# A change to a kernel

A Trainium2 kernel in raw Bass. Each change is traced through the code before it is run; then its result is given, and at the end why.

## The inputs

From the reference program:

~~~python
kernel_name = 'mk_vit_tower_d1_tok_img768_r4_45f281'
~~~

The reference program's inputs, by name, type and shape:

~~~text
x: float32 [32, 3, 64, 64]
L0_tok_W: float32 [192, 768]
L0_tok_b: float32 [192]
L0_attn_W_in: float32 [192, 768]
L0_attn_b_in: float32 [768]
L0_attn_conv_w: float32 [384, 1, 4]
L0_attn_conv_b: float32 [384]
L0_attn_W_x: float32 [384, 32]
L0_attn_b_x: float32 [32]
L0_attn_W_dt: float32 [384, 384]
L0_attn_b_dt: float32 [384]
L0_attn_W_out: float32 [384, 192]
L0_attn_b_out: float32 [192]
L0_ffn_ln1_w: float32 [192]
L0_ffn_ln1_b: float32 [192]
L0_ffn_ln2_w: float32 [192]
L0_ffn_ln2_b: float32 [192]
L0_ffn_attn_qkv_w: float32 [192, 576]
L0_ffn_attn_qkv_b: float32 [576]
L0_ffn_attn_proj_w: float32 [192, 192]
L0_ffn_attn_proj_b: float32 [192]
L0_ffn_w_g: float32 [192, 8]
L0_ffn_exp_fc_w: float32 [8, 192, 768]
L0_ffn_exp_fc_b: float32 [8, 1, 768]
L0_ffn_exp_proj_w: float32 [8, 768, 192]
L0_ffn_exp_proj_b: float32 [8, 1, 192]
~~~

## The kernel

This version passes the check below. Parts that the changes do not touch are left out, as marked.

~~~python
from contextlib import ExitStack
import numpy as np
import concourse.bass as bass
from concourse import mybir
from concourse.alu_op_type import AluOpType as ALU
F32 = mybir.dt.float32
BF16 = mybir.dt.bfloat16
I32 = mybir.dt.int32
ACT = mybir.ActivationFunctionType
AX_X = mybir.AxisListType.X
P = 128
B, T = 32, 16
N = B * T
NT = N // P
BT = P // T
D = 192
HALF = D // 2
PIX = 768
KP = PIX // P
PIECES = 6
INNER = 384
KI = INNER // P
S = 8
SS = S * S
TAPS = 4
HEADS, DH = 12, 16
HH = HEADS // 2
PAIR = 2 * DH
PAIRS = HALF // PAIR
U = 2
UB, UN = B // U, N // U
UT = NT // U
IP = P // PAIR
E, TOPK = 8, 2
CAP = 160
# ... lines 36 to 38 left out
QUAD = 4
REST = CAP - P
assert REST * QUAD == P
HB = 5
F = 768
KF = F // P
J = TOPK * NT
EPS = 1e-5
NEG = -1.0e30
ZERO = 256
WIN = INNER + S
PP_BIN, PP_CW, PP_CB, PP_FCB = 0, KI, KI + KI * TAPS, 2 * KI + KI * TAPS
PP_W = PP_FCB + E * KF
QP_L1W, QP_L1B, QP_L2W, QP_L2B, QP_QB, QP_KB, QP_W = 0, 2, 4, 6, 8, 10, 12
SP_DT, SP_C, SP_Z, SP_W = 0, 1, 2, 3
C_ID, C_TRI, C_ONE = 0, P, 2 * P
C_CM = 3 * P
C_TOKEN = C_CM + T
C_SLOT = C_TOKEN + NT * E * 3
C_BF = C_SLOT + CAP
C_HM = C_BF
C_BM = C_HM + 2
C_CHOICE = C_BM + 2
C_HALF = C_CHOICE + J * E
C_HOLE = C_HALF + NT
C_NHOLE = C_HOLE + E + E // QUAD
C_W = C_NHOLE + E + E // QUAD
PARTS = 3
NOWHERE = 1000.0
OUTPUTS = []
for e in range(E):
    OUTPUTS.append((e, e))
    if e % QUAD == QUAD - 1:
        OUTPUTS.append((e - QUAD + 1, e))
SENT = len(OUTPUTS) - 2
WARM = (6, 20, 4, 8, 2, 20, 4, 12, 6, 3, 7, 4, 6, 6, 0)
IDLE0, IDLE1 = (5, 19, 27), (0, 7, 15, 23, 27)
O_BANK = ((7, 0, 3, 4), (1, 2, 5, 6))
H2_BANK = (5, 6, 7, 0)
PT_BANK = (5, 6, 6, 5)
X1_BANK = (7, 0, 3, 4)
def constants():
    c = np.zeros((P, C_W), np.float32)
    p = np.arange(P)
    c[:, C_ID:C_ID + P] = np.eye(P)
# ... lines 84 to 94 left out
    c[:, C_CHOICE:C_CHOICE + J * E] = np.tile(np.arange(E), J)
# ... lines 96 to 100 left out
def vit_block(nc, patches, tok_w, w_in, w_z, w_state, w_out, qkv_w, proj_w, gate_w, fc_w, pj_w,
              pp, qp, sp_par, rows, pj_b, consts, out):
    ctx = ExitStack()
    with ctx:
        def sb(name, shape, dt=F32):
            return ctx.enter_context(nc.sbuf_tensor(name, shape, dt))
        def sem(name):
            return ctx.enter_context(nc.semaphore(name))
        choice_out = nc.dram_tensor("choice_out", (J * P + SENT * P, D), F32).ap()
        bank = [ctx.enter_context(nc.psum_tensor(f"bank{i}", [P, 512], F32)) for i in range(8)]
        cst = sb("cst", [P, C_W])
        cstb = sb("cstb", [P, C_BF], BF16)
        ppt = sb("ppt", [P, PP_W])
        qpt = sb("qpt", [HALF, QP_W])
# ... lines 115 to 119 left out
        win = sb("win", [HALF, 2, INNER])
# ... lines 121 to 123 left out
        qkvw = sb("qkvw", [HALF, 2, 3 * D])
# ... lines 125 to 130 left out
        h2 = sb("h2", [P, NT, D])
        xh = sb("xh", [P, NT, D])
        xp = sb("xp", [P, NT, D])
        x1 = sb("x1", [P, NT, D])
        st = sb("st", [P, NT, 6])
        mv = sb("mv", [P, NT, 2])
        ve = sb("ve", [P, 2 * NT])
        rstd = sb("rstd", [P, 2 * NT])
        xT = sb("xT", [HALF, 2, N])
# ... lines 140 to 190 left out
        ident = cst[:, C_ID:C_ID + P]
# ... lines 192 to 201 left out
        tok_acc, ln_T, xz_acc, st_acc, ssm_acc, qk_acc, v_acc, s_acc, p_T, o_acc, x1_acc = (sem(n) for n in (
            "tok_acc", "ln_T", "xz_acc", "st_acc", "ssm_acc", "qk_acc", "v_acc", "s_acc", "p_T", "o_acc", "x1_acc"))
        lg_acc, pos_acc, xb_acc, fc_acc, pj_acc = (sem(n) for n in ("lg_acc", "pos_acc", "xb_acc", "fc_acc", "pj_acc"))
        ln_ready, xT_act, xT_dve, conv_in, conv_out, xc_ready, small_ready = (sem(n) for n in (
            "ln_ready", "xT_act", "xT_dve", "conv_in", "conv_out", "xc_ready", "small_ready"))
# ... lines 207 to 211 left out
        xpb_ready, h2_ready, base_ready, gap_ready, wgt_ready, hotb_ready, put_ready, oh_ready = (sem(n) for n in (
            "xpb_ready", "h2_ready", "base_ready", "gap_ready", "wgt_ready", "hotb_ready", "put_ready",
            "oh_ready"))
# ... lines 215 to 221 left out
        x1_ready, put_sum, stats_ready = sem("x1_ready"), sem("put_sum"), sem("stats_ready")
        var_ready, rstd_ready = sem("var_ready"), sem("rstd_ready")
        def pT(t):
            return bank[PT_BANK[t]][:, 0:D].rearrange("p (h q) -> p h q", h=HEADS)
        block = ctx.enter_context(nc.Block())
        @block.sync
        def _(sync):
            for i in range(PIECES):
                k = slice(i * KP // PIECES, (i + 1) * KP // PIECES)
                sync.dma_start(pat[:, k, :], patches[:, k, :]).then_inc(in_tok[i], 16)
            sync.dma_start(win[:], w_in).then_inc(in_ssm, 16)
            sync.dma_start(winz[:], w_z).then_inc(in_ssm, 16)
            sync.dma_start(wst[:], w_state).then_inc(in_ssm, 16)
            sync.dma_start(wout[:], w_out).then_inc(in_ssm, 16)
            sync.dma_start(qkvw[:], qkv_w).then_inc(in_attn, 16)
            sync.dma_start(projw[:], proj_w).then_inc(in_attn, 16)
            sync.dma_start(gatew[:], gate_w).then_inc(in_attn, 16)
# ... lines 239 to 254 left out
            for t in range(NT):
                sync.wait_ge(res_ready, t + 1)
                sync.dma_start(out[t * P:(t + 1) * P, :], h2[:, t, :]).then_inc(stored, 16)
            sync.wait_ge(stored, 16 * NT)
        @block.gpsimd
        def _(pool):
            steps = [0]
            def step(ins):
                steps[0] += 1
                ins.then_inc(pool_step, 1)
                pool.wait_ge(pool_step, steps[0])
            def rstd_of(n):
                pool.wait_ge(var_ready, n)
                nc.gpsimd.tensor_tensor(rstd[:, 0:NT], ve[:, 0:NT], cst[:, C_HALF:C_HALF + NT],
                                        ALU.pow).then_inc(rstd_ready, 1)
            pool.wait_ge(in_cst, 16)
            rstd_of(1)
            pool.wait_ge(in_rows, 16)
            pool.wait_ge(ln_ready, NT)
            nc.gpsimd.tensor_tensor(h[:], h[:], row[:, 1:2, :].to_broadcast([P, NT, D]), ALU.add).then_inc(hb_ready, 1)
            rstd_of(2)
            step(nc.gpsimd.tensor_tensor(rstd[:, NT:2 * NT], ve[:, NT:2 * NT], cst[:, C_HALF:C_HALF + NT], ALU.pow))
            pool.wait_ge(h2_ready, NT)
            for t in range(NT):
                ins = nc.gpsimd.tensor_scalar(xp[:, t, :], h2[:, t, :], mv[:, t, 0:1], rstd[:, NT + t:NT + t + 1],
                                              ALU.subtract, ALU.mult)
            step(ins)
            nc.gpsimd.tensor_tensor(xp[:], xp[:], row[:, 3:4, :].to_broadcast([P, NT, D]), ALU.add).then_inc(xpb_ready, 1)
            rstd_of(3)
            pool.wait_ge(part_act, 1)
            nc.gpsimd.tensor_tensor(left, xh[:], parts[:, 0, :, :], ALU.subtract).then_inc(part_pool, 1)
            pool.wait_ge(part_act, 2)
            pool.wait_ge(part_pool, 1)
            nc.gpsimd.tensor_tensor(parts[:, 2, :, :], left, parts[:, 1, :, :], ALU.subtract).then_inc(part_pool, 1)
            nc.gpsimd.tensor_tensor(h2[:], h2[:], x1[:], ALU.add).then_inc(base_ready, 1)
            pool.wait_ge(zero_rows, 16)
            for n in range(SENT):
                pool.wait_ge(put_ready, n + 1)
                pool.wait_ge(y_ready, n + 1)
                nc.gpsimd.indirect_dma_start(
                    out=choice_out, out_offset=bass.IndirectOffsetOnAxis(ap=put[:, n:n + 1], axis=0),
                    in_=y_rows[:, n, :], in_offset=None).then_inc(scattered, 16)
        @block.scalar
        def _(act):
            for i in range(PIECES):
                k = slice(i * KP // PIECES, (i + 1) * KP // PIECES)
                act.dma_start(tokw[:, k, :], tok_w[:, k, :]).then_inc(in_tok[i], 16)
            act.dma_start(cst[:], consts).then_inc(in_cst, 16)
            act.dma_start(ppt[:], pp).then_inc(in_small, 16)
            act.dma_start(qpt[:], qp).then_inc(in_small, 16)
            act.dma_start(spt[:], sp_par).then_inc(in_small, 16)
            act.dma_start(row[:], rows.partition_broadcast(P)).then_inc(in_rows, 16)
            act.wait_ge(zeros_ready, 1)
            nc.scalar.activation(sz[:, 0:1], zeros[0:SS, 0:1], ACT.Silu)
            act.wait_ge(in_cst, 16)
            nc.scalar.activation(cstb[:], cst[:, 0:C_BF], ACT.Copy).then_inc(cstb_ready, 1)
            act.wait_ge(ln_T, 1)
            nc.scalar.activation(xT[:, 0, :], bank[4][0:HALF, :], ACT.Copy).then_inc(xT_act, 1)
            act.wait_ge(bcw_ready, 1)
            for m in range(KI):
                act.wait_ge(xz_acc, m + 1)
                nc.scalar.activation(conv[:, 0, m, :], bank[(6 + m) % 8][:], ACT.Identity,
                                     bias=ppt[:, PP_BIN + m:PP_BIN + m + 1]).then_inc(conv_in, 1)
                own = PP_CW + m * TAPS + TAPS - 1
                nc.scalar.activation(conv[:, 1, m, :], bank[(6 + m) % 8][:], ACT.Identity, scale=ppt[:, own:own + 1],
                                     bias=bcw[:, m:m + 1]).then_inc(conv_in, 1)
            act.wait_ge(xz_acc, KI + 1)
            for m in range(KI):
                act.wait_ge(conv_out, m + 1)
                nc.scalar.activation(xc[:, m, :], conv[:, 1, m, :], ACT.Silu,
                                     bias=ppt[:, PP_CB + m:PP_CB + m + 1]).then_inc(xc_ready, 1)
                if m == 0:
                    nc.scalar.activation(sz[:], bank[1][0:SS, :], ACT.Silu, bias=spt[0:SS, SP_Z:SP_Z + 1]).then_inc(
                        sz_ready, 1)
            act.wait_ge(xrep_acc, 1)
            nc.scalar.activation(xrep[SS:2 * SS, :], bank[3][SS:2 * SS, :], ACT.Copy).then_inc(xrep_ready, 1)
            act.wait_ge(st_acc, 1)
            act.wait_ge(small_ready, 2)
            nc.scalar.activation(decay[:], bank[2][0:SS, :], ACT.Sigmoid, scale=-1.0, bias=ndtb[:]).then_inc(decay_ready, 1)
            for t in range(NT):
                act.wait_ge(ssm_acc, t + 1)
                act.wait_ge(stats_ready, t + 1)
                nc.scalar.activation(h2[:, t, :], bank[H2_BANK[t]][:, 0:D], ACT.Copy).then_inc(h2_ready, 1)
            act.wait_ge(ln_T, 3)
            nc.scalar.activation(xT[:, 0, :], bank[1][0:HALF, :], ACT.Identity, scale=qpt[:, QP_L1W:QP_L1W + 1],
                                 bias=qpt[:, QP_L1B:QP_L1B + 1]).then_inc(xT_act, 1)
            act.wait_ge(qk_acc, 1)
            act.wait_ge(small_ready, 2)
            for a in range(2):
                nc.scalar.activation(qx[:, 0, :, a, :], bank[3][0:HALF, :].rearrange("p (b q) -> p b q", b=B),
                                     ACT.Identity, scale=hmask[:, a:a + 1], bias=qbm[:, a:a + 1]).then_inc(qx_act, 1)
            act.wait_ge(qk_acc, 4)
            nc.scalar.activation(kT[:, 1, :], bank[6][0:HALF, :], ACT.Identity,
                                 bias=qpt[:, QP_KB + 1:QP_KB + 2]).then_inc(kT_act, 1)
            def spread_probabilities(t):
                act.wait_ge(p_T, t + 1)
                for a in range(2):
                    nc.scalar.activation(px[:, t, :, a, :], pT(t), ACT.Copy, scale=bmask[:, a:a + 1]).then_inc(
                        px_act, 1)
            def outputs_of_even_heads(u):
                act.wait_ge(o_acc, u + 1)
                for i in range(IP):
                    nc.scalar.activation(o_half[:, u, i, :], bank[O_BANK[u][i]][0:HALF, 0:P], ACT.Copy,
                                         scale=bmask[0:HALF, 0:1]).then_inc(o_ready, 1)
            act.wait_ge(shifted, 1)
            nc.scalar.activation(prob[:, 0, :], prob[:, 0, :], ACT.Exp).then_inc(exp_ready, 1)
            for t in range(NT // U):
                spread_probabilities(t)
            act.wait_ge(shifted, 2)
            nc.scalar.activation(prob[:, 1, :], prob[:, 1, :], ACT.Exp).then_inc(exp_ready, 1)
            outputs_of_even_heads(0)
            spread_probabilities(NT - 1)
            outputs_of_even_heads(1)
            act.wait_ge(ln_T, 5)
            nc.scalar.activation(xT[:, 0, :], bank[1][0:HALF, :], ACT.Identity, scale=qpt[:, QP_L2W:QP_L2W + 1],
                                 bias=qpt[:, QP_L2B:QP_L2B + 1]).then_inc(xT_act, 1)
            act.wait_ge(ln_ready, 3 * NT)
            nc.scalar.activation(parts[:, 0, :, :], xh[:], ACT.Copy).then_inc(part_act, 1)
            act.wait_ge(part_pool, 1)
            nc.scalar.activation(parts[:, 1, :, :], left, ACT.Copy).then_inc(part_act, 1)
            act.wait_ge(gap_ready, 1)
            for k in range(TOPK):
                nc.scalar.activation(wgt[:, k * NT:(k + 1) * NT], gap[:], ACT.Sigmoid,
                                     scale=(1.0, -1.0)[k]).then_inc(wgt_ready, 1)
            for e in range(E):
                for m in range(2):
# ... lines 381 to 385 left out
                    for n in range(KF // 2):
                        f = m * KF // 2 + n
                        nc.scalar.activation(
                            hid[:, e % HB, f, :], bank[2 * (e % 2) + m][:, n * CAP:(n + 1) * CAP], ACT.Gelu,
                            bias=ppt[:, PP_FCB + e * KF + f:PP_FCB + e * KF + f + 1]).then_inc(hid_ready, 1)
        @block.tensor
        def _(pe):
            mm = nc.tensor.matmul
            def keep_warm(to, n):
                for _ in range(n):
                    mm(to[:], zeros_b[:, 0:P], zeros_b[:], start=True, stop=True)
            def transpose_halves(to, src, signal, ready):
                for c in range(2):
                    for t in range(NT):
                        if c == 0:
                            ready(t)
                        ins = nc.tensor.transpose(to[c][0:HALF, t * P:(t + 1) * P], src[:, t, c * HALF:(c + 1) * HALF],
                                                  ident)
                    ins.then_inc(signal, 1)
            def normalised(n):
                return lambda t: pe.wait_ge(ln_ready, n * NT + t + 1)
            pe.wait_ge(zeros_ready, 1)
            keep_warm(bank[7], WARM[0])
            for i in range(PIECES - 2):
                pe.wait_ge(in_tok[i], 32)
                for t in range(NT):
                    mm(bank[t][:, 0:D], pat[:, i, t * P:(t + 1) * P], tokw[:, i, :], start=(i == 0), stop=False)
            pe.wait_ge(in_tok[PIECES - 2], 32)
            pe.wait_ge(in_tok[PIECES - 1], 32)
            for t in range(NT):
                for i in (PIECES - 2, PIECES - 1):
                    ins = mm(bank[t][:, 0:D], pat[:, i, t * P:(t + 1) * P], tokw[:, i, :],
                             start=False, stop=(i == PIECES - 1))
                ins.then_inc(tok_acc, 1)
            pe.wait_ge(in_cst, 16)
            keep_warm(bank[7], WARM[1])
            transpose_halves((bank[4], bank[5]), xh, ln_T, normalised(0))
            pe.wait_ge(in_ssm, 64)
            keep_warm(bank[3], WARM[2])
            pe.wait_ge(xT_act, 1)
            pe.wait_ge(xT_dve, 1)
            for m in range(KI):
                for c in range(2):
                    ins = mm(bank[(6 + m) % 8][:], win[:, c, m * P:(m + 1) * P], xT[:, c, :], start=(c == 0), stop=(c == 1))
                ins.then_inc(xz_acc, 1)
            for c in range(2):
                ins = mm(bank[1][0:SS, :], winz[:, c, :], xT[:, c, :], start=(c == 0), stop=(c == 1))
            ins.then_inc(xz_acc, 1)
            keep_warm(bank[3], WARM[3])
            for k in range(KI):
# ... lines 436 to 442 left out
                if k in (0, KI - 1):
                    ins.then_inc((xrep_acc, None, c_acc)[k], 1)
            pe.wait_ge(hb_ready, 1)
            for t in range(NT):
                mm(bank[H2_BANK[t]][:, 0:D], ident, h[:, t, :], start=True, stop=False)
            keep_warm(bank[1], WARM[4])
            pe.wait_ge(g_ready, 1)
            for t in range(NT):
                mm(bank[H2_BANK[t]][:, 0:D], cz[:, t * P:(t + 1) * P], wout[:], start=False, stop=True).then_inc(ssm_acc, 1)
            keep_warm(bank[3], WARM[5])
            transpose_halves((bank[1], bank[2]), xh, ln_T, normalised(1))
            keep_warm(bank[3], WARM[6])
            pe.wait_ge(in_attn, 48)
            pe.wait_ge(xT_act, 2)
            pe.wait_ge(xT_dve, 2)
            def query_or_key(kind, c, k):
                at = kind * D + c * HALF
                ins = mm(bank[3 + 2 * kind + c][0:HALF, :], qkvw[:, k, at:at + HALF], xT[:, k, :],
                         start=(k == 0), stop=(k == 1))
                if k == 1:
                    ins.then_inc(qk_acc, 1)
            def values(t):
                for k in range(2):
                    ins = mm(bank[(7, 0)[t // 2]][:, (t % 2) * D:(t % 2 + 1) * D], xT[:, k, t * P:(t + 1) * P],
                             qkvw[:, k, 2 * D:3 * D], start=(k == 0), stop=(k == 1))
                ins.then_inc(v_acc, 1)
            def scores(c, b):
                u, at = b // UB, c * UN + b % UB * T
                for i in range(PAIRS):
                    r = slice(i * PAIR, (i + 1) * PAIR)
                    ins = mm(bank[1 + u][r, at:at + T], qx[r, c, b, :, :].rearrange("p h q -> p (h q)"),
                             kT[r, c, b * T:(b + 1) * T], start=False, stop=(c == 1 and b % UB == UB - 1),
                             skip_group_check=True, tile_position=(i * PAIR, i * PAIR))
                if c == 1 and b % UB == UB - 1:
                    ins.then_inc(s_acc, 1)
            for kind in range(2):
                for k in range(2):
                    query_or_key(kind, 0, k)
            pe.wait_ge(cstb_ready, 1)
            for u in range(U):
                mm(bank[1 + u][0:HALF, :], cstb[0:HALF, C_ID:C_ID + HALF],
                   cstb[0:HALF, C_CM:C_CM + T].unsqueeze(1).to_broadcast([HALF, B, T]), start=True, stop=False,
                   skip_group_check=True)
            values(0)
# ... lines 487 to 503 left out
            def transpose_probabilities(u):
                pe.wait_ge(prob_ready, u + 1)
                for t in range(u * UT, (u + 1) * UT):
                    for c in range(2):
                        at = c * UN + t % UT * P
                        ins = nc.tensor.transpose(bank[PT_BANK[t]][:, c * HALF:(c + 1) * HALF], prob[:, u, at:at + P],
                                                  ident[0:HALF, 0:HALF])
                    ins.then_inc(p_T, 1)
            def attend(u):
                for t in range(u * UT, (u + 1) * UT):
                    if t == NT - 2:
                        pe.wait_ge(px_dve, 1)
                    else:
                        pe.wait_ge(px_act, 2 * min(t + 1, NT - 1))
                for t in range(u * UT, (u + 1) * UT):
                    for pair in range(HEADS // 2):
                        c, g = pair // PAIRS, pair % PAIRS
                        for i in range(IP):
                            r = slice(i * PAIR, (i + 1) * PAIR)
                            if (pair, i) == (HEADS // 4, 0):
                                keep_warm(bank[(6, 3)[u]], WARM[14])
                            ins = mm(bank[O_BANK[u][i]][g * PAIR:(g + 1) * PAIR, 0:2 * P].rearrange(
                                         "p (h k n) -> p h k n", h=2, k=2 * UT)[:, :, t % UT * 2 + c, :],
                                     v[r, t, pair * PAIR:(pair + 1) * PAIR],
                                     px[r, t, 2 * pair:2 * pair + 2, :, :].rearrange("p h a q -> p h (a q)"),
                                     start=True, stop=True, tile_position=(i * PAIR, g * PAIR))
                ins.then_inc(o_acc, 1)
            def project_attention(u):
                pe.wait_ge(oT_ready, IP * (u + 1))
                for t in range(u * UT, (u + 1) * UT):
                    for k in range(2):
                        ins = mm(bank[X1_BANK[t]][:, 0:D], oT[:, 2 * t + k, :, :].rearrange("p i n -> p (i n)"), projw[:, k, :],
                                 start=(k == 0), stop=(k == 1))
                    ins.then_inc(x1_acc, 1)
# ... lines 538 to 542 left out
            keep_warm(bank[6], WARM[12])
            transpose_probabilities(1)
            project_attention(0)
            keep_warm(bank[1], WARM[13])
            attend(1)
            project_attention(1)
            keep_warm(bank[5], WARM[7])
            transpose_halves((bank[1], bank[2]), xh, ln_T, normalised(2))
            pe.wait_ge(xT_act, 3)
            pe.wait_ge(xT_dve, 3)
            for t in range(NT):
                for k in range(2):
                    for j in range(QUAD):
                        at = t * P + j * REST
                        ins = mm(bank[3][j * REST:(j + 1) * REST, t * E:(t + 1) * E], xT[:, k, at:at + REST],
                                 gatew[:, k, :], start=(k == 0), stop=(k == 1), tile_position=(0, j * REST))
            ins.then_inc(lg_acc, 1)
            keep_warm(bank[4], WARM[8])
# ... lines 561 to 602 left out
            def hidden(e):
                pe.wait_ge(xbT_ready, 2 * (e + 1))
                pe.wait_ge(in_fc[e], 16)
                if e >= 2:
                    pe.wait_ge(hid_ready, KF * (e - 1))
                for f in range(KF):
                    to = bank[2 * (e % 2) + f // (KF // 2)][:, f % (KF // 2) * CAP:(f % (KF // 2) + 1) * CAP]
                    for c in range(2):
                        ins = mm(to, fcw[:, e, c, f * P:(f + 1) * P], xbT[:, e % 2, c, :], start=(c == 0), stop=(c == 1))
                    if f % (KF // 2) == KF // 2 - 1:
                        ins.then_inc(fc_acc, 1)
# ... lines 614 to 650 left out
        def _(dve):
            V = nc.vector
            steps, sums = [0], [0]
            def step(ins):
                steps[0] += 1
                ins.then_inc(dve_step, 1)
                dve.wait_ge(dve_step, steps[0])
            norms = [0]
            def layer_norm(src, to, both=False, added=None, summed=None, copied=None):
                for t in range(NT):
                    if added:
                        added(t)
                    ins = V.bn_stats(st[:, t, :], summed(t) if summed else src[:, t, :])
                    if summed:
                        ins.then_inc(stats_ready, 1)
                if not summed:
                    step(ins)
                else:
                    dve.wait_ge(stats_ready, NT)
                for t in range(NT):
                    ins = V.bn_aggr(mv[:, t, :], st[:, t, :])
                step(ins)
                if both:
                    V.tensor_scalar(ve[:, 0:NT], mv[:, :, 1], 1.0 + EPS, EPS * EPS, ALU.mult, ALU.add)
                    V.tensor_scalar(ve[:, NT:2 * NT], mv[:, :, 1], EPS, None, ALU.add).then_inc(var_ready, 1)
                else:
                    V.tensor_scalar(ve[:, 0:NT], mv[:, :, 1], EPS, None, ALU.add).then_inc(var_ready, 1)
                norms[0] += 1
                if copied:
                    copied()
                dve.wait_ge(rstd_ready, norms[0])
                for t in range(NT):
                    V.tensor_scalar(to[:, t, :], src[:, t, :], mv[:, t, 0:1], rstd[:, t:t + 1],
                                    ALU.subtract, ALU.mult).then_inc(ln_ready, 1)
            V.memset(zeros[:], 0.0).then_inc(zeros_ready, 1)
            dve.wait_ge(in_rows, 16)
            def add_b(t):
                dve.wait_ge(tok_acc, t + 1)
                V.tensor_tensor(h[:, t, :], bank[t][:, 0:D], row[:, 0, :], ALU.add).then_inc(h_ready, 1)
                dve.wait_ge(h_ready, t + 1)
            layer_norm(h, xh, added=add_b)
            dve.wait_ge(in_small, 48)
            dve.wait_ge(in_cst, 16)
            V.tensor_scalar(ndtb[:], spt[0:SS, SP_DT:SP_DT + 1], -1.0, None, ALU.mult).then_inc(small_ready, 1)
            cw = ppt[:, PP_CW:PP_CW + KI * TAPS].rearrange("p (m s) -> p m s", m=KI)[:, :, TAPS - 1]
            V.tensor_tensor(bcw[:], ppt[:, PP_BIN:PP_BIN + KI], cw, ALU.mult).then_inc(bcw_ready, 1)
            dve.wait_ge(ln_T, 2)
            V.tensor_copy(xT[:, 1, :], bank[5][0:HALF, :]).then_inc(xT_dve, 1)
            V.tensor_scalar(qbm[:], hmask, qpt[:, QP_QB:QP_QB + 1], None, ALU.mult).then_inc(small_ready, 1)
            for m in range(KI):
                dve.wait_ge(conv_in, 2 * (m + 1))
                tap = PP_CW + m * TAPS
                xv = conv[:, 0, m, :].rearrange("p (b t) -> p b t", b=B)
                sv = conv[:, 1, m, :].rearrange("p (b t) -> p b t", b=B)
# ... lines 705 to 715 left out
            step(V.memset(decay[:].rearrange("p (b t) -> p b t", b=B)[:, :, 0:1], 0.0))
            step(V.tensor_tensor_scan(hs, decay[:], bx[:], 0.0, ALU.mult, ALU.add))
            dve.wait_ge(c_acc, 1)
            dve.wait_ge(sz_ready, 1)
            step(V.scalar_tensor_tensor(cz[:], bank[3][0:SS, :], spt[0:SS, SP_C:SP_C + 1], sz[:], ALU.add, ALU.mult))
            V.tensor_tensor(cz[:], hs, cz[:], ALU.mult).then_inc(g_ready, 1)
            layer_norm(h2, xh, both=True, added=lambda t: dve.wait_ge(ssm_acc, t + 1),
                       summed=lambda t: bank[H2_BANK[t]][:, 0:D], copied=lambda: dve.wait_ge(h2_ready, NT))
            dve.wait_ge(ln_T, 4)
            V.tensor_scalar(xT[:, 1, :], bank[2][0:HALF, :], qpt[:, QP_L1W + 1:QP_L1W + 2], qpt[:, QP_L1B + 1:QP_L1B + 2],
                            ALU.mult, ALU.add).then_inc(xT_dve, 1)
            dve.wait_ge(qk_acc, 2)
            V.tensor_scalar(kT[:, 0, :], bank[5][0:HALF, :], qpt[:, QP_KB:QP_KB + 1], None, ALU.add).then_inc(kT_dve, 1)
            dve.wait_ge(qk_acc, 3)
            for a in range(2):
                V.tensor_scalar(qx[:, 1, :, a, :], bank[4][0:HALF, :].rearrange("p (b q) -> p b q", b=B),
                                qpt[:, QP_QB + 1:QP_QB + 2], hmask[:, a:a + 1], ALU.add, ALU.mult).then_inc(qx_dve, 1)
            def copy_values(g):
                dve.wait_ge(v_acc, 2 * g + 2)
                V.tensor_tensor(v[:, 2 * g:2 * g + 2, :], bank[(7, 0)[g]][:, 0:2 * D].rearrange(
                    "p (t d) -> p t d", t=2), row[:, 2:3, :].to_broadcast([P, 2, D]), ALU.add).then_inc(v_ready, 1)
            def shift(u):
                dve.wait_ge(s_acc, u + 1)
                scores = bank[1 + u][0:HALF, :].rearrange("p (b k) -> p b k", k=T)
                step(V.tensor_reduce(top_score[:], scores, AX_X, ALU.max))
                V.tensor_tensor(prob[:, u, :].rearrange("p (b k) -> p b k", k=T), scores,
                                top_score[:].unsqueeze(2).to_broadcast([HALF, 2 * UB, T]), ALU.subtract).then_inc(
                                    shifted, 1)
            def normalise(u):
                dve.wait_ge(exp_ready, u + 1)
                weights = prob[:, u, :].rearrange("p (b k) -> p b k", k=T)
                step(V.tensor_reduce(total[:, u, :], weights, AX_X, ALU.add))
                step(V.reciprocal(total[:, u, :], total[:, u, :]))
                V.tensor_tensor(weights, weights, total[:, u, :].unsqueeze(2).to_broadcast([HALF, 2 * UB, T]),
                                ALU.mult).then_inc(prob_ready, 1)
            def outputs_of_odd_heads(u):
                for i in range(IP):
                    dve.wait_ge(o_ready, IP * u + i + 1)
                    V.scalar_tensor_tensor(oT[:, u * 2 * UT:(u + 1) * 2 * UT, i, :],
                                           bank[O_BANK[u][i]][0:HALF, P:2 * P].rearrange("p (k n) -> p k n", k=2 * UT),
                                           bmask[0:HALF, 1:2],
                                           o_half[:, u, i, :].rearrange("p (k n) -> p k n", k=2 * UT), ALU.mult, ALU.add).then_inc(oT_ready, 1)
            copy_values(0)
            shift(0)
# ... lines 760 to 764 left out
            dve.wait_ge(p_T, NT - 1)
            V.tensor_tensor(px[:, NT - 2, :, :, :],
                            pT(NT - 2).unsqueeze(2).to_broadcast([P, HEADS, 2, T]),
                            bmask.unsqueeze(1).unsqueeze(3).to_broadcast([P, HEADS, 2, T]), ALU.mult).then_inc(px_dve, 1)
            dve.wait_ge(xpb_ready, 1)
            def add_attention(t):
                if t == UT:
                    outputs_of_odd_heads(1)
                dve.wait_ge(x1_acc, t + 1)
                V.tensor_tensor(x1[:, t, :], bank[X1_BANK[t]][:, 0:D], xp[:, t, :], ALU.add).then_inc(x1_ready, 1)
                dve.wait_ge(x1_ready, t + 1)
            layer_norm(x1, xh, added=add_attention)
            dve.wait_ge(ln_T, 6)
            V.tensor_scalar(xT[:, 1, :], bank[2][0:HALF, :], qpt[:, QP_L2W + 1:QP_L2W + 2], qpt[:, QP_L2B + 1:QP_L2B + 2],
                            ALU.mult, ALU.add).then_inc(xT_dve, 1)
            dve.wait_ge(lg_acc, 1)
            for t in range(NT):
                ins = V.max(top[:, t, :], bank[3][:, t * E:(t + 1) * E])
            step(ins)
            for t in range(NT):
                ins = V.max_index(chosen[:, t, :], top[:, t, :], bank[3][:, t * E:(t + 1) * E])
# ... lines 786 to 790 left out
            ins.then_inc(hotb_ready, 1)
            V.tensor_tensor(gap[:], top[:, :, 0], top[:, :, 1], ALU.subtract).then_inc(gap_ready, 1)
            dve.wait_ge(hotb_ready, 1)
            V.scalar_tensor_tensor(token[:, :, :, 2], hotb[:, NT:J, :], float(N), token[:, :, :, 2],
                                   ALU.mult, ALU.add).then_inc(token_ready, 1)
            step(V.tensor_tensor(miss[:], hotb[:, 0:NT, :], hotb[:, NT:J, :], ALU.add))
            step(V.tensor_scalar(miss[:], miss[:], -NOWHERE, NOWHERE, ALU.mult, ALU.add))
# ... lines 798 to 801 left out
            def one_hot(e):
                if e >= 2:
                    dve.wait_ge(xb_acc, e - 1)
                for t in range(NT):
                    V.tensor_scalar(oh[:, e % 2, t, :], cstb[:, C_SLOT:C_SLOT + CAP], place[:, t, e:e + 1], None,
                                    ALU.is_equal).then_inc(oh_ready, 1)
            def affine(e):
                dve.wait_ge(xb_acc, e + 1)
                if e >= 2:
                    dve.wait_ge(fc_acc, 2 * (e - 1))
                for c in range(2):
                    V.tensor_scalar(xbT[:, e % 2, c, :], bank[5 + e % 2][0:HALF, c * CAP:(c + 1) * CAP],
                                    qpt[:, QP_L2W + c:QP_L2W + c + 1], qpt[:, QP_L2B + c:QP_L2B + c + 1],
                                    ALU.mult, ALU.add).then_inc(xbT_ready, 1)
            def rows_of_slots(e):
                j = e % QUAD
                to = bank[5 + e % 2]
                for n, r, at in ((OUTPUTS.index((e, e)), slice(0, P), 2 * CAP),
                                 (OUTPUTS.index((e - j, e - j + QUAD - 1)), slice(j * REST, (j + 1) * REST), 2 * CAP + 4)):
                    if n >= SENT:
                        V.tensor_reduce(slot_share[r, n - SENT:n - SENT + 1],
                                        to[r, at + 8:at + 8 + PARTS], AX_X, ALU.add)
                    V.tensor_copy(row_of[r, n, 0:3], to[r, at:at + 3]).then_inc(put_sum, 1)
                    sums[0] += 1
                    dve.wait_ge(put_sum, sums[0])
# ... lines 827 to 837 left out
            def slots_by_token(n):
                step(V.tensor_scalar(row_of[:, SENT + n, 0:1], slot_token[:, n:n + 1], float(N), -float(N),
                                     ALU.is_ge, ALU.mult))
                step(V.tensor_tensor(slot_token[:, n:n + 1], slot_token[:, n:n + 1], row_of[:, SENT + n, 0:1], ALU.add))
                for t in range(NT):
                    ins = V.tensor_scalar(in_tile[:, n, t:t + 1], slot_token[:, n:n + 1], -float(t * P), None, ALU.add)
                step(ins)
                for t in range(NT):
                    ins = V.tensor_scalar(comb[:, n, t * P:(t + 1) * P], cst[:, C_SLOT:C_SLOT + P], in_tile[:, n, t:t + 1],
                                          slot_share[:, n:n + 1], ALU.is_equal, ALU.mult)
                ins.then_inc(comb_ready, 1)
            def split_shares():
                dve.wait_ge(wgt_ready, 2)
                for k, to in enumerate((share, share2)):
                    ins = V.tensor_tensor(to[:], hotb[:, k * NT:(k + 1) * NT, E - QUAD:E],
                                          wgt[:, k * NT:(k + 1) * NT].unsqueeze(2).to_broadcast([P, NT, QUAD]), ALU.mult)
                step(ins)
                step(V.tensor_tensor(share[:], share[:], share2[:], ALU.add))
                for part in range(PARTS - 1):
                    step(V.tensor_copy(share_part[:, part, :, :], share[:]))
                    step(V.tensor_tensor(share[:], share[:], share_part[:, part, :, :], ALU.subtract))
                V.tensor_copy(share_part[:, PARTS - 1, :, :], share[:]).then_inc(share_ready, 1)
            def outputs(n):
                dve.wait_ge(pj_acc, n + 1)
                first_e, last_e = OUTPUTS[n]
                own = first_e if first_e == last_e else E + first_e // QUAD
                V.tensor_tensor(y_rows[:, n, :], bank[(4, 7)[n % 2]][:, 0:D], pjb[:, own, :], ALU.add).then_inc(y_ready, 1)
# ... lines 865 to 889 left out
            def add_choice(k, t):
                if k == 0:
                    dve.wait_ge(gathered[t], 16)
                else:
                    dve.wait_ge(choice_added, t + 1)
                V.scalar_tensor_tensor(h2[:, t, :], got[:, k * NT + t, :], wgt[:, k * NT + t:k * NT + t + 1], h2[:, t, :],
                                       ALU.mult, ALU.add).then_inc(choice_added, 1)
            for t in range(NT):
                add_choice(0, t)
# ... lines 899 to 903 left out
            for t in range(NT):
                dve.wait_ge(choice_added, NT + t + 1)
                dve.wait_ge(comb_acc, t + 1)
                V.tensor_tensor(h2[:, t, :], bank[t][:, 0:D], h2[:, t, :], ALU.add).then_inc(res_ready, 1)
def kernel(x, L0_tok_W, L0_tok_b, L0_attn_W_in, L0_attn_b_in, L0_attn_conv_w, L0_attn_conv_b, L0_attn_W_x,
           L0_attn_b_x, L0_attn_W_dt, L0_attn_b_dt, L0_attn_W_out, L0_attn_b_out, L0_ffn_ln1_w, L0_ffn_ln1_b,
# ... lines 910 to 914 left out
    def a(v):
        return np.asarray(v)
    def halves(w):
        return a(w).reshape(2, HALF, -1).transpose(1, 0, 2)
    def chunks(w):
        w = a(w)
        return w.reshape(w.shape[0] // P, P, -1).transpose(1, 0, 2)
    def by_j(w):
        return np.tile(w, S)
    def by_i(w):
        return np.repeat(w, S, axis=-1)
# ... lines 926 to 963 left out
    for name, v in data.items():
        v = np.ascontiguousarray(v)
        arrays[f"in_{name}"] = v
        args.append(nc.dram_tensor(f"in_{name}", v.shape, mybir.dt.from_np(v.dtype), kind="ExternalInput").ap())
    args.append(nc.dram_tensor("out_0_dram", (N, D), F32, kind="ExternalOutput").ap())
# ... lines 969 to 972 left out
~~~

## The check

Each version is built for the chip and then run in the instruction-level simulator with its race detector on. The run must end, and the outputs must be finite and agree with the reference within bounds. A version can fail by a data race, a semaphore race, a deadlock, NaN or inf, wrong values, a read of memory that it has not written, or a refusal by the build. The simulator fills memory that was never written with NaN and refuses most reads of bytes that still belong to an earlier tile.

## Change 1, to the kernel above

~~~diff
--- before.py
+++ after.py
@@ -71,9 +71,10 @@
     if e % QUAD == QUAD - 1:
         OUTPUTS.append((e - QUAD + 1, e))
 SENT = len(OUTPUTS) - 2
-WARM = (6, 20, 4, 8, 2, 20, 4, 12, 6, 3, 7, 4, 6, 6, 0)
+WARM = (6, 20, 4, 8, 2, 20, 4, 12, 6, 3, 7, 4, 6, 6, 0, 2, 2, 2)
 IDLE0, IDLE1 = (5, 19, 27), (0, 7, 15, 23, 27)
 O_BANK = ((7, 0, 3, 4), (1, 2, 5, 6))
+T_BANK = (((4, 5), (2, 3)), ((1, 2), (7, 0)), ((1, 2), (5, 6)))
 H2_BANK = (5, 6, 7, 0)
 PT_BANK = (5, 6, 6, 5)
 X1_BANK = (7, 0, 3, 4)
@@ -264,15 +265,16 @@
                 ins.then_inc(pool_step, 1)
                 pool.wait_ge(pool_step, steps[0])
             def rstd_of(n):
-                pool.wait_ge(var_ready, n)
-                nc.gpsimd.tensor_tensor(rstd[:, 0:NT], ve[:, 0:NT], cst[:, C_HALF:C_HALF + NT],
-                                        ALU.pow).then_inc(rstd_ready, 1)
+                for u in range(U):
+                    pool.wait_ge(var_ready, U * n + u + 1)
+                    nc.gpsimd.tensor_tensor(rstd[:, u * UT:(u + 1) * UT], ve[:, u * UT:(u + 1) * UT],
+                                            cst[:, C_HALF:C_HALF + UT], ALU.pow).then_inc(rstd_ready, 1)
             pool.wait_ge(in_cst, 16)
-            rstd_of(1)
+            rstd_of(0)
             pool.wait_ge(in_rows, 16)
             pool.wait_ge(ln_ready, NT)
             nc.gpsimd.tensor_tensor(h[:], h[:], row[:, 1:2, :].to_broadcast([P, NT, D]), ALU.add).then_inc(hb_ready, 1)
-            rstd_of(2)
+            rstd_of(1)
             step(nc.gpsimd.tensor_tensor(rstd[:, NT:2 * NT], ve[:, NT:2 * NT], cst[:, C_HALF:C_HALF + NT], ALU.pow))
             pool.wait_ge(h2_ready, NT)
             for t in range(NT):
@@ -280,7 +282,7 @@
                                               ALU.subtract, ALU.mult)
             step(ins)
             nc.gpsimd.tensor_tensor(xp[:], xp[:], row[:, 3:4, :].to_broadcast([P, NT, D]), ALU.add).then_inc(xpb_ready, 1)
-            rstd_of(3)
+            rstd_of(2)
             pool.wait_ge(part_act, 1)
             nc.gpsimd.tensor_tensor(left, xh[:], parts[:, 0, :, :], ALU.subtract).then_inc(part_pool, 1)
             pool.wait_ge(part_act, 2)
@@ -308,8 +310,10 @@
             nc.scalar.activation(sz[:, 0:1], zeros[0:SS, 0:1], ACT.Silu)
             act.wait_ge(in_cst, 16)
             nc.scalar.activation(cstb[:], cst[:, 0:C_BF], ACT.Copy).then_inc(cstb_ready, 1)
-            act.wait_ge(ln_T, 1)
-            nc.scalar.activation(xT[:, 0, :], bank[4][0:HALF, :], ACT.Copy).then_inc(xT_act, 1)
+            for u in range(U):
+                act.wait_ge(ln_T, 2 * u + 1)
+                nc.scalar.activation(xT[:, 0, u * UN:(u + 1) * UN], bank[T_BANK[0][u][0]][0:HALF, 0:UN],
+                                     ACT.Copy).then_inc(xT_act, 1)
             act.wait_ge(bcw_ready, 1)
             for m in range(KI):
                 act.wait_ge(xz_acc, m + 1)
@@ -335,9 +339,11 @@
                 act.wait_ge(ssm_acc, t + 1)
                 act.wait_ge(stats_ready, t + 1)
                 nc.scalar.activation(h2[:, t, :], bank[H2_BANK[t]][:, 0:D], ACT.Copy).then_inc(h2_ready, 1)
-            act.wait_ge(ln_T, 3)
-            nc.scalar.activation(xT[:, 0, :], bank[1][0:HALF, :], ACT.Identity, scale=qpt[:, QP_L1W:QP_L1W + 1],
-                                 bias=qpt[:, QP_L1B:QP_L1B + 1]).then_inc(xT_act, 1)
+            for u in range(U):
+                act.wait_ge(ln_T, 4 + 2 * u + 1)
+                nc.scalar.activation(xT[:, 0, u * UN:(u + 1) * UN], bank[T_BANK[1][u][0]][0:HALF, 0:UN], ACT.Identity,
+                                     scale=qpt[:, QP_L1W:QP_L1W + 1],
+                                     bias=qpt[:, QP_L1B:QP_L1B + 1]).then_inc(xT_act, 1)
             act.wait_ge(qk_acc, 1)
             act.wait_ge(small_ready, 2)
             for a in range(2):
@@ -365,9 +371,11 @@
             outputs_of_even_heads(0)
             spread_probabilities(NT - 1)
             outputs_of_even_heads(1)
-            act.wait_ge(ln_T, 5)
-            nc.scalar.activation(xT[:, 0, :], bank[1][0:HALF, :], ACT.Identity, scale=qpt[:, QP_L2W:QP_L2W + 1],
-                                 bias=qpt[:, QP_L2B:QP_L2B + 1]).then_inc(xT_act, 1)
+            for u in range(U):
+                act.wait_ge(ln_T, 8 + 2 * u + 1)
+                nc.scalar.activation(xT[:, 0, u * UN:(u + 1) * UN], bank[T_BANK[2][u][0]][0:HALF, 0:UN], ACT.Identity,
+                                     scale=qpt[:, QP_L2W:QP_L2W + 1],
+                                     bias=qpt[:, QP_L2B:QP_L2B + 1]).then_inc(xT_act, 1)
             act.wait_ge(ln_ready, 3 * NT)
             nc.scalar.activation(parts[:, 0, :, :], xh[:], ACT.Copy).then_inc(part_act, 1)
             act.wait_ge(part_pool, 1)
@@ -394,16 +402,21 @@
             def keep_warm(to, n):
                 for _ in range(n):
                     mm(to[:], zeros_b[:, 0:P], zeros_b[:], start=True, stop=True)
-            def transpose_halves(to, src, signal, ready):
-                for c in range(2):
-                    for t in range(NT):
-                        if c == 0:
-                            ready(t)
-                        ins = nc.tensor.transpose(to[c][0:HALF, t * P:(t + 1) * P], src[:, t, c * HALF:(c + 1) * HALF],
-                                                  ident)
-                    ins.then_inc(signal, 1)
-            def normalised(n):
-                return lambda t: pe.wait_ge(ln_ready, n * NT + t + 1)
+            def transpose_normalised(n, idle):
+                for u in range(U):
+                    if u == 1:
+                        keep_warm(bank[T_BANK[n][u][0]], idle)
+                    for c in range(2):
+                        for i in range(UT):
+                            t = u * UT + i
+                            if c == 0:
+                                pe.wait_ge(ln_ready, n * NT + t + 1)
+                            ins = nc.tensor.transpose(bank[T_BANK[n][u][c]][0:HALF, i * P:(i + 1) * P],
+                                                      xh[:, t, c * HALF:(c + 1) * HALF], ident)
+                        ins.then_inc(ln_T, 1)
+            def input_ready(n, u):
+                pe.wait_ge(xT_act, U * n + u + 1)
+                pe.wait_ge(xT_dve, U * n + u + 1)
             pe.wait_ge(zeros_ready, 1)
             keep_warm(bank[7], WARM[0])
             for i in range(PIECES - 2):
@@ -419,14 +432,17 @@
                 ins.then_inc(tok_acc, 1)
             pe.wait_ge(in_cst, 16)
             keep_warm(bank[7], WARM[1])
-            transpose_halves((bank[4], bank[5]), xh, ln_T, normalised(0))
+            transpose_normalised(0, WARM[15])
             pe.wait_ge(in_ssm, 64)
-            keep_warm(bank[3], WARM[2])
-            pe.wait_ge(xT_act, 1)
-            pe.wait_ge(xT_dve, 1)
+            keep_warm(bank[7], WARM[2])
             for m in range(KI):
-                for c in range(2):
-                    ins = mm(bank[(6 + m) % 8][:], win[:, c, m * P:(m + 1) * P], xT[:, c, :], start=(c == 0), stop=(c == 1))
+                for u in range(U):
+                    n = slice(u * UN, (u + 1) * UN)
+                    if m == 0:
+                        input_ready(0, u)
+                    for c in range(2):
+                        ins = mm(bank[(6 + m) % 8][:, n], win[:, c, m * P:(m + 1) * P], xT[:, c, n], start=(c == 0),
+                                 stop=(c == 1))
                 ins.then_inc(xz_acc, 1)
             for c in range(2):
                 ins = mm(bank[1][0:SS, :], winz[:, c, :], xT[:, c, :], start=(c == 0), stop=(c == 1))
@@ -450,16 +466,15 @@
             for t in range(NT):
                 mm(bank[H2_BANK[t]][:, 0:D], cz[:, t * P:(t + 1) * P], wout[:], start=False, stop=True).then_inc(ssm_acc, 1)
             keep_warm(bank[3], WARM[5])
-            transpose_halves((bank[1], bank[2]), xh, ln_T, normalised(1))
+            transpose_normalised(1, WARM[16])
             keep_warm(bank[3], WARM[6])
             pe.wait_ge(in_attn, 48)
-            pe.wait_ge(xT_act, 2)
-            pe.wait_ge(xT_dve, 2)
-            def query_or_key(kind, c, k):
-                at = kind * D + c * HALF
-                ins = mm(bank[3 + 2 * kind + c][0:HALF, :], qkvw[:, k, at:at + HALF], xT[:, k, :],
-                         start=(k == 0), stop=(k == 1))
-                if k == 1:
+            def query_or_key(kind, c, u):
+                at, n = kind * D + c * HALF, slice(u * UN, (u + 1) * UN)
+                for k in range(2):
+                    ins = mm(bank[3 + 2 * kind + c][0:HALF, n], qkvw[:, k, at:at + HALF], xT[:, k, n],
+                             start=(k == 0), stop=(k == 1))
+                if u == U - 1:
                     ins.then_inc(qk_acc, 1)
             def values(t):
                 for k in range(2):
@@ -476,8 +491,10 @@
                 if c == 1 and b % UB == UB - 1:
                     ins.then_inc(s_acc, 1)
             for kind in range(2):
-                for k in range(2):
-                    query_or_key(kind, 0, k)
+                for u in range(U):
+                    if kind == 0:
+                        input_ready(1, u)
+                    query_or_key(kind, 0, u)
             pe.wait_ge(cstb_ready, 1)
             for u in range(U):
                 mm(bank[1 + u][0:HALF, :], cstb[0:HALF, C_ID:C_ID + HALF],
@@ -546,11 +563,11 @@
             keep_warm(bank[1], WARM[13])
             attend(1)
             project_attention(1)
-            keep_warm(bank[5], WARM[7])
-            transpose_halves((bank[1], bank[2]), xh, ln_T, normalised(2))
-            pe.wait_ge(xT_act, 3)
-            pe.wait_ge(xT_dve, 3)
-            for t in range(NT):
+            keep_warm(bank[1], WARM[7])
+            transpose_normalised(2, WARM[17])
+            for t in range(NT):
+                if t % UT == 0:
+                    input_ready(2, t // UT)
                 for k in range(2):
                     for j in range(QUAD):
                         at = t * P + j * REST
@@ -655,47 +672,64 @@
                 steps[0] += 1
                 ins.then_inc(dve_step, 1)
                 dve.wait_ge(dve_step, steps[0])
-            norms = [0]
-            def layer_norm(src, to, both=False, added=None, summed=None, copied=None):
-                for t in range(NT):
-                    if added:
+            def layer_norm(n, src, added, summed=None, affine=None, first_early=False):
+                def statistics(u):
+                    g = slice(u * UT, (u + 1) * UT)
+                    for t in range(u * UT, (u + 1) * UT):
                         added(t)
-                    ins = V.bn_stats(st[:, t, :], summed(t) if summed else src[:, t, :])
+                        ins = V.bn_stats(st[:, t, :], summed(t) if summed else src[:, t, :])
+                        ins.then_inc(stats_ready, 1)
+                    dve.wait_ge(stats_ready, n * NT + (u + 1) * UT)
+                    for t in range(u * UT, (u + 1) * UT):
+                        ins = V.bn_aggr(mv[:, t, :], st[:, t, :])
+                    step(ins)
                     if summed:
-                        ins.then_inc(stats_ready, 1)
-                if not summed:
-                    step(ins)
+                        V.tensor_scalar(ve[:, NT + u * UT:NT + (u + 1) * UT], mv[:, g, 1], EPS, None, ALU.add)
+                        V.tensor_scalar(ve[:, g], mv[:, g, 1], 1.0 + EPS, EPS * EPS, ALU.mult,
+                                        ALU.add).then_inc(var_ready, 1)
+                    else:
+                        V.tensor_scalar(ve[:, g], mv[:, g, 1], EPS, None, ALU.add).then_inc(var_ready, 1)
+                def normalised(u):
+                    dve.wait_ge(rstd_ready, U * n + u + 1)
+                    if summed:
+                        dve.wait_ge(h2_ready, (u + 1) * UT)
+                    for t in range(u * UT, (u + 1) * UT):
+                        V.tensor_scalar(xh[:, t, :], src[:, t, :], mv[:, t, 0:1], rstd[:, t:t + 1],
+                                        ALU.subtract, ALU.mult).then_inc(ln_ready, 1)
+                def transposed(u):
+                    dve.wait_ge(ln_T, 2 * (U * n + u) + 2)
+                    to, at = xT[:, 1, u * UN:(u + 1) * UN], bank[T_BANK[n][u][1]][0:HALF, 0:UN]
+                    if affine is None:
+                        V.tensor_copy(to, at).then_inc(xT_dve, 1)
+                    else:
+                        V.tensor_scalar(to, at, qpt[:, affine[0] + 1:affine[0] + 2], qpt[:, affine[1] + 1:affine[1] + 2],
+                                        ALU.mult, ALU.add).then_inc(xT_dve, 1)
+                statistics(0)
+                if first_early:
+                    outputs_of_odd_heads(1)
+                    normalised(0)
+                    statistics(1)
+                    transposed(0)
                 else:
-                    dve.wait_ge(stats_ready, NT)
-                for t in range(NT):
-                    ins = V.bn_aggr(mv[:, t, :], st[:, t, :])
-                step(ins)
-                if both:
-                    V.tensor_scalar(ve[:, 0:NT], mv[:, :, 1], 1.0 + EPS, EPS * EPS, ALU.mult, ALU.add)
-                    V.tensor_scalar(ve[:, NT:2 * NT], mv[:, :, 1], EPS, None, ALU.add).then_inc(var_ready, 1)
-                else:
-                    V.tensor_scalar(ve[:, 0:NT], mv[:, :, 1], EPS, None, ALU.add).then_inc(var_ready, 1)
-                norms[0] += 1
-                if copied:
-                    copied()
-                dve.wait_ge(rstd_ready, norms[0])
-                for t in range(NT):
-                    V.tensor_scalar(to[:, t, :], src[:, t, :], mv[:, t, 0:1], rstd[:, t:t + 1],
-                                    ALU.subtract, ALU.mult).then_inc(ln_ready, 1)
+                    statistics(1)
+                    normalised(0)
+                normalised(1)
+                if not first_early:
+                    transposed(0)
+                return transposed
             V.memset(zeros[:], 0.0).then_inc(zeros_ready, 1)
             dve.wait_ge(in_rows, 16)
             def add_b(t):
                 dve.wait_ge(tok_acc, t + 1)
                 V.tensor_tensor(h[:, t, :], bank[t][:, 0:D], row[:, 0, :], ALU.add).then_inc(h_ready, 1)
                 dve.wait_ge(h_ready, t + 1)
-            layer_norm(h, xh, added=add_b)
+            last_transposed = layer_norm(0, h, add_b)
             dve.wait_ge(in_small, 48)
             dve.wait_ge(in_cst, 16)
             V.tensor_scalar(ndtb[:], spt[0:SS, SP_DT:SP_DT + 1], -1.0, None, ALU.mult).then_inc(small_ready, 1)
             cw = ppt[:, PP_CW:PP_CW + KI * TAPS].rearrange("p (m s) -> p m s", m=KI)[:, :, TAPS - 1]
             V.tensor_tensor(bcw[:], ppt[:, PP_BIN:PP_BIN + KI], cw, ALU.mult).then_inc(bcw_ready, 1)
-            dve.wait_ge(ln_T, 2)
-            V.tensor_copy(xT[:, 1, :], bank[5][0:HALF, :]).then_inc(xT_dve, 1)
+            last_transposed(1)
             V.tensor_scalar(qbm[:], hmask, qpt[:, QP_QB:QP_QB + 1], None, ALU.mult).then_inc(small_ready, 1)
             for m in range(KI):
                 dve.wait_ge(conv_in, 2 * (m + 1))
@@ -719,11 +753,8 @@
             dve.wait_ge(sz_ready, 1)
             step(V.scalar_tensor_tensor(cz[:], bank[3][0:SS, :], spt[0:SS, SP_C:SP_C + 1], sz[:], ALU.add, ALU.mult))
             V.tensor_tensor(cz[:], hs, cz[:], ALU.mult).then_inc(g_ready, 1)
-            layer_norm(h2, xh, both=True, added=lambda t: dve.wait_ge(ssm_acc, t + 1),
-                       summed=lambda t: bank[H2_BANK[t]][:, 0:D], copied=lambda: dve.wait_ge(h2_ready, NT))
-            dve.wait_ge(ln_T, 4)
-            V.tensor_scalar(xT[:, 1, :], bank[2][0:HALF, :], qpt[:, QP_L1W + 1:QP_L1W + 2], qpt[:, QP_L1B + 1:QP_L1B + 2],
-                            ALU.mult, ALU.add).then_inc(xT_dve, 1)
+            layer_norm(1, h2, lambda t: dve.wait_ge(ssm_acc, t + 1), lambda t: bank[H2_BANK[t]][:, 0:D],
+                       (QP_L1W, QP_L1B))(1)
             dve.wait_ge(qk_acc, 2)
             V.tensor_scalar(kT[:, 0, :], bank[5][0:HALF, :], qpt[:, QP_KB:QP_KB + 1], None, ALU.add).then_inc(kT_dve, 1)
             dve.wait_ge(qk_acc, 3)
@@ -768,15 +799,10 @@
                             bmask.unsqueeze(1).unsqueeze(3).to_broadcast([P, HEADS, 2, T]), ALU.mult).then_inc(px_dve, 1)
             dve.wait_ge(xpb_ready, 1)
             def add_attention(t):
-                if t == UT:
-                    outputs_of_odd_heads(1)
                 dve.wait_ge(x1_acc, t + 1)
                 V.tensor_tensor(x1[:, t, :], bank[X1_BANK[t]][:, 0:D], xp[:, t, :], ALU.add).then_inc(x1_ready, 1)
                 dve.wait_ge(x1_ready, t + 1)
-            layer_norm(x1, xh, added=add_attention)
-            dve.wait_ge(ln_T, 6)
-            V.tensor_scalar(xT[:, 1, :], bank[2][0:HALF, :], qpt[:, QP_L2W + 1:QP_L2W + 2], qpt[:, QP_L2B + 1:QP_L2B + 2],
-                            ALU.mult, ALU.add).then_inc(xT_dve, 1)
+            layer_norm(2, x1, add_attention, None, (QP_L2W, QP_L2B), True)(1)
             dve.wait_ge(lg_acc, 1)
             for t in range(NT):
                 ins = V.max(top[:, t, :], bank[3][:, t * E:(t + 1) * E])
~~~

### Trace

1. The diff in its order.
- `WARM` gains entries 15 to 17 (2 each). `T_BANK` names transpose banks per norm, half and c.
- Pool: `rstd_of` splits into halves on `var_ready` and `rstd_ready`, and is called with 0, 1, 2.
- Scalar: three `xT[:, 0, ...]` fills split into halves on `ln_T`, `xT_act`.
- Tensor: `transpose_normalised` with a `keep_warm` between halves, `input_ready`, split xz, query/key and gate inputs. Warm banks become 7 and 1 at two places.
- Vector: `layer_norm` is rewritten. `stats_ready` is now incremented in every norm, and the `copied` hook becomes a per-half `h2_ready` wait. `outputs_of_odd_heads(1)` moves inside.

2. Pool counts. Norm n, half u waits `var_ready` at 2n+u+1, giving 1..6. Vector increments it once per `statistics(u)`, six in all. `rstd_ready` follows the same numbers. For norm 1 the `ve[:, NT + ...]` write comes just before the signalled `ve[:, g]` write, whose signal Pool awaits before its `pow` on `ve[:, NT:2*NT]`. In `rstd_of`, `C_HALF` is read at its first UT=2 columns; its fill is in `constants`, left out.

3. `ln_T` counts. Each half adds 2: norm 0 gives 1..4, norm 1 gives 5..8, norm 2 gives 9..12. Scalar waits 1, 3; 5, 7; 9, 11. Vector waits `2 * (U * n + u) + 2` = 2, 4; 6, 8; 10, 12. These match c=0 for Scalar and c=1 for Vector. The two readers use different banks: 4/5, 2/3, and so on.

4. Norm 0 banks. Could `keep_warm(bank[2], 2)` at u=1 overwrite token sums in bank 2? Tensor has passed `ln_ready` >= 2. Vector runs `statistics(0)`, `statistics(1)`, then `normalised(0)`. `add_b(3)` ends in `dve.wait_ge(h_ready, 4)`, so banks 0 to 3 have been read before `ln_ready` reaches 1. That closes it. The xz products for m=0 go to bank 6 in two column halves; the first group is complete before the second `start=True` clears bits, so no partial sum is lost. m=1 takes bank 7, m=2 bank 0, z bank 1. The next warm matmul, bank 3, comes after `xT_dve` >= 2, the reader's own signal.

5. Norm 1, Scalar side. The copy loop is unchanged:
`act.wait_ge(ssm_acc, t + 1)`, `act.wait_ge(stats_ready, t + 1)`, then the Copy from `bank[H2_BANK[t]]`.
Before, only norm 1 passed `summed`, so `stats_ready` counted 1..4 exactly for the `bn_stats` reads of these banks. Now norm 0 already increments it four times: `ins = V.bn_stats(...)`, `ins.then_inc(stats_ready, 1)`. Norm 1 moves it from 4 to 8, and Vector itself waits `n * NT + (u + 1) * UT` = 6, 8. Does Scalar's threshold move? No hunk touches it: it stays at 1, 2, 3, 4, all met since norm 0.

6. Consequence at t=0: `ssm_acc` reaches 1, which releases both Vector's `added(0)` and Scalar's copy. Vector reads `bank[5][:, 0:192]` by `bn_stats`; Scalar reads the same bank and all its partitions. Nothing orders them in either direction. The same holds for t=1 (bank 6), t=2 (bank 7) and t=3 (bank 0). The Trainium skill's PSUM page states that a ScalarE read with a VectorE read in one bank and quadrant raises `PSUM_COLLISION`, and readers mostly get wrong data. So the pair is a bank conflict even though both are reads.

7. Is there also a write against a read? Tensor at norm 1, u=1 issues `keep_warm(bank[7], 2)`, since `T_BANK[1][1][0]` is 7. The last wait before it is `ln_ready` >= 6, from the c=0, t=1 transpose. Vector's `normalised(0)` needs `rstd_ready` >= 3 and `h2_ready` >= 2, which covers only the copies of t=0, 1 from banks 5 and 6. Scalar's copy of t=2 from bank 7 raises `h2_ready` to 3, awaited by Vector only in `normalised(1)` (>= 4) and by Pool before `xp`. Neither is before this warm matmul: Pool's `rstd_of(1)` precedes its `h2_ready` wait. So a zero write into bank 7 has no ordering with Scalar's read of bank 7 for h2 tile 2. The Vector read of bank 7 is safe, since `statistics(1)` waited `stats_ready` >= 8. The real transposes are safe too, because they wait `ln_ready` 7, which implies `h2_ready` 4.

8. Remaining norm 1 users. Query/key writes banks 3 and 5 after `input_ready(1, u)`, and score masks enter banks 1 and 2 after both halves of `xT` are done, so `T_BANK[1][0]` is free. `values(0)` writes bank 7, after `xT_act` 4, the reader of that bank. Lines 487 to 503 are left out; further callers of `query_or_key` are not seen.

9. Norm 2 order: could it hang? `statistics(0)` needs `x1_acc` 2, from `project_attention(0)`, which precedes `attend(1)`. `outputs_of_odd_heads(1)` then needs `o_ready`, fed by Scalar after `o_acc` 2, which does not depend on norm 2. `project_attention(1)` needs `oT_ready` 8, after which Tensor may overwrite banks 1, 2, 5, 6. `normalised(0)` gives `ln_ready` 10, `statistics(1)` needs `x1_acc` 4, `transposed(0)` needs `ln_T` 10: all are produced with no need of `ln_ready` 11. No cycle appears. Gate matmuls write bank 3 after `ln_ready` 12, hence after the `x1` read of bank 3.

10. Weighing. No deadlock or count shortfall shows in the printed lines, and values up to norm 1 stay intact. The first fault met is at norm 1: Scalar's copy and Vector's `bn_stats` share each H2 bank with the guard stale (4 already reached). Just after it stands the unordered `keep_warm(bank[7])` write against Scalar's read of tile 2. Both are accesses that no wait orders, whatever the timing, and a race detector should report one of them before any value is compared. The forecast is a data race, with a PSUM bank conflict as its form.

Verdict before the run: it fails with a data race (chance of passing: 4 in 100).

### Result

The version failed with a data race.

~~~text
PsumBankConflict: PSUM bank conflict (core 0): Activation READ(bank5) and the earlier DVE READ(bank5) both use PSUM bank 5, partitions 0-31, and nothing orders them: the earlier instruction is DVE instruction #39 and engine Activation is only synchronized with DVE instructions through #38.
Prior Instruction I-1657 : DVE BNStats wait:S[ssm_acc]>=1 out=[dt.float32@st_set:[[24, 128], [1, 6]]] in=[dt.float32@bank5_set:[[512, 128], [1, 192]]]  update:S[stats_ready]++1
Current Instruction I-226 : ACT Activation wait:S[stats_ready]>=1 out=[dt.float32@h2_set:[[768, 128], [1, 192]]] in=[dt.float32@bank5_set:[[512, 128], [1, 192]], 0, 1, 0] func=ActivationFunctionType.Copy  update:S[h2_ready]++1
~~~

## Trying a fix

Steps 5 and 6 found this: Activation's `stats_ready` >= 1 is met in norm 0, leaving DVE #39's bank 5 read unordered. The threshold needs NT added. Step 7's second fault needs a warm bank without pending readers; bank 3, already warmed by `WARM[5]`, serves in norm 1.

~~~diff
--- before.py
+++ after.py
@@ -338,5 +338,5 @@
             for t in range(NT):
                 act.wait_ge(ssm_acc, t + 1)
-                act.wait_ge(stats_ready, t + 1)
+                act.wait_ge(stats_ready, NT + t + 1)
                 nc.scalar.activation(h2[:, t, :], bank[H2_BANK[t]][:, 0:D], ACT.Copy).then_inc(h2_ready, 1)
             for u in range(U):
@@ -406,5 +406,5 @@
                 for u in range(U):
                     if u == 1:
-                        keep_warm(bank[T_BANK[n][u][0]], idle)
+                        keep_warm(bank[(2, 3, 5)[n]], idle)
                     for c in range(2):
                         for i in range(UT):
~~~

Scalar now waits for 5 to 8, each raised by the `bn_stats` of the same tile, and Vector raises all four before its first `h2_ready` wait, so no cycle arises. Banks 2 and 5 stay the warm banks of norms 0 and 2; bank 3 has no reader left in norm 1. The transposes into banks 7 and 0 still follow `h2_ready` 4. The remaining risk is in left-out query and score lines. Chance of passing: 87 in 100.

The patched version passed the check.

The pass confirms the two hunks together; neither was run alone, so the bank 3 hunk rests on the code, and the patched version was not run on a chip. Restoring the `bn_stats`-before-copy order of each tile cures the reported fault without extra order. The change's halves and norm 1's warm matmuls stay, and nothing is given up.

## Why change 1 failed

The message and the Trainium skill's PSUM page give one rule: two engines' accesses to one bank and quadrant must be ordered, reads included. Before the change, the untouched thresholds counted only norm 1's reads of the H2 banks, which ordered each copy.

The second rule is that a warm matmul is a write, so every pending read of its bank must be finished before it. Before the change, norm 1's transposes used banks 1 and 2 and its warm matmuls banks 1 and 3, away from the H2 banks.

On a chip, the page reports `PSUM_COLLISION` and mostly wrong data for overlapping ScalarE and VectorE reads.

The trace in hindsight. The forecast was right. Step 5 decided it by its recount, and step 6 named the pair that was reported.

Step 7's second fault was never run on its own. By the code it is real, and the threshold hunk alone would leave it: `ln_ready` >= 6 rests on `h2_ready` 2, which leaves the copy of tile 2 open. The patched version warms bank 3 in norm 1.

Step 2 left the `C_HALF` fill unseen, and step 8 left further `query_or_key` callers unseen; the pass shows no failure from either.

To carry over. When a change makes a counting semaphore advance in more phases than before, recompute every wait on it on every engine, including waits in lines that the diff does not touch.
